# A change to a kernel

A Trainium2 kernel in raw Bass. Each change is traced through the code before it is run; then its result is given, and at the end why.

## The inputs

From the reference program:

~~~python
kernel_name = 'mk_perceiver_d1_seqx_r2_a373e8'
~~~

The reference program's inputs, by name, type and shape:

~~~text
x: float32 [8, 64, 512]
ctx_1024: float32 [8, 1601, 512]
mask_BxS2_if0: int32 [8, 1601]
L0_xattn_Wk: float32 [512, 512]
L0_xattn_bk: float32 [512]
L0_xattn_Wv: float32 [512, 512]
L0_xattn_bv: float32 [512]
L0_xattn_Wq: float32 [512, 512]
L0_xattn_bq: float32 [512]
L0_xattn_Woff: float32 [80, 512]
L0_xattn_boff: float32 [80]
L0_xattn_Wo: float32 [512, 512]
L0_xattn_bo: float32 [512]
L0_attn_log_A: float32 [512]
L0_attn_W_B: float32 [512, 512]
L0_attn_b_B: float32 [512]
L0_attn_W_C: float32 [512, 512]
L0_attn_b_C: float32 [512]
L0_attn_W_D: float32 [512, 512]
L0_attn_b_D: float32 [512]
L0_attn_log_dt: float32 [1]
L0_ffn_router_weight: float32 [16, 512]
L0_ffn_router_bias: float32 [16]
L0_ffn_w_gate: float32 [16, 256, 512]
L0_ffn_w_up: float32 [16, 256, 512]
L0_ffn_w_down: float32 [16, 512, 256]
~~~

## The kernel

This version passes the check below. Parts that the changes do not touch are left out, as marked.

~~~python
from contextlib import ExitStack
import numpy as np
import concourse.bass as bass
from concourse import mybir
P = 128
B, S, D, M = 8, 64, 512, 1601
T = B * S
NT = T // P
KC = D // P
H, NK = 16, 5
HD = D // H
NB = 13
DEAD = 32
E, I = 16, 256
EPS = 1e-5
MAGIC = 12582912.0
ALU = mybir.AluOpType
ACT = mybir.ActivationFunctionType
AX = mybir.AxisListType
F32 = mybir.dt.float32
F16 = mybir.dt.float16
I32 = mybir.dt.int32
C_BOFF, C_REF, C_BQ, C_BB, C_LOGA, C_DT, C_VLD, C_NEGP, C_N = 0, 2, 4, 8, 12, 16, 17, 18, 19
INPUTS = [
    ("x", (T, D), F32), ("ctx", (NB, P, B, KC, P), F32), ("mask", (P, B, 13), I32),
    ("wkv", (P, KC, 2 * D), F32), ("bkv", (1, 2 * D), F32), ("wq", (P, KC, D), F32),
    ("woff", (P, KC, 2, 104), F32), ("cols", (P, C_N), F32), ("loc", (1, T), F32),
    ("sel", (104, 40), F16), ("zsel", (P, 254), F32), ("bsel", (P, 64, P), F16),
    ("ident", (P, P), F32), ("vld", (NB, P, 1), F32), ("wo", (P, 8, D), F32),
    ("rows", (3, D), F32), ("wb", (P, KC, D), F32), ("wc", (P, KC, D), F32),
    ("wd", (P, KC, D), F32), ("rw", (P, KC, E), F32), ("rb", (1, E), F32),
    ("low", (1, 16 + 256), F32), ("wgu", (E, P, KC, 2 * I), F32), ("wdn", (E, P, 2, D), F32),
]
class Queue:
    def __init__(self, sem):
        self.sem, self.n, self.at, self.items, self.last = sem, 0, {}, [], None
    def do(self, fn, mark=None, wait=()):
        if mark:
            self.n += 1
            self.at[mark] = self.n
            self.last = mark
        self.items.append((fn, mark, wait))
def emit(q, eng, queues, dsem):
    seen = {}
    for fn, mark, wait in q.items:
        for w in wait:
            who, what = w.split(".", 1)
            sem, value = (dsem[what], 16) if who == "d" else (queues[who].sem, queues[who].at[what])
            if seen.get((who, what) if who == "d" else who, 0) < value:
                seen[(who, what) if who == "d" else who] = value
                eng.wait_ge(sem, value)
        ins = fn()
        if mark:
            ins.then_inc(q.sem, 1)
def program(nc, io, out):
    with ExitStack() as ctx:
        def sb(name, shape, dt=F32):
            return ctx.enter_context(nc.sbuf_tensor(name, shape, dt))
        def sem(name):
            return ctx.enter_context(nc.semaphore(name))
        acc_r = sb("acc_r", [P, 20480])
# ... lines 62 to 64 left out
        qm_r = sb("qm_r", [P, 4096])
        w_r = sb("w_r", [P, 5120])
        ix = sb("ix", [104, 2 * T])
        rp = sb("rp", [104, 2 * T], F16)
        bkv = sb("bkv", [P, 2 * D])
        sel = sb("sel", [104, 40], F16)
        cols = sb("cols", [P, C_N])
        ident = sb("ident", [P, P])
        mk = sb("mk", [P, B, 13], I32)
        ones = sb("ones", [P, P])
        zsel = sb("zsel", [P, 254])
        st6 = sb("st6", [P, NT, 6])
        st2 = sb("st2", [P, NT, 2])
        rstd = sb("rstd", [P, NT])
        small = sb("small", [P, 64])
        flagi = sb("flagi", [1, 1], I32)
        vcol = sb("vcol", [P, 1])
        tmpg = sb("tmpg", [P, 320])
        rbt = sb("rbt", [P, E])
        lowt = sb("lowt", [P, 272])
        comb = sb("comb", [P, NT, E])
        psum = ctx.enter_context(nc.psum_tensor("psum", [P, 8, 512], F32))
        def bank(i):
            return psum[:, i, :]
        acc = acc_r[:, :].rearrange("p (u c) -> p u c", c=320)
        kv = kv_r[:, :].rearrange("p (b e) -> p b e", b=B)
        wkv = wkv_r[:, :].rearrange("p (k e) -> p k e", k=KC)
        ctxt = ctx_r[:, :].rearrange("p (b k m) -> p b k m", b=B, k=KC)
        qm = qm_r[:, :].rearrange("p (t n) -> p t n", t=8)
        hat = w_r[:, :].rearrange("p (s r n) -> p s r n", s=2, r=10)
        def part(base, off, n):
            return base[:, off:off + n]
        def tile4(base, off):
            return part(base, off, 2048).rearrange("p (k n) -> p k n", k=4)
        xa, xna, xta, wq, qpt = (tile4(acc_r, 2048 * i) for i in range(5))
        woff = part(acc_r, 10240, KC * 208).rearrange("p (k g c) -> p k g c", k=KC, g=2)
        pos = [acc_r[0:104, 11264 + 1024 * i:12288 + 1024 * i] for i in range(4)]
        loct = acc_r[0:104, 15360:15872]
        bsel = kv_r[:, 0:4096].bitcast(F16).rearrange("p (u c) -> p u c", c=P)
        wo = kv_r[:, 4096:8192].rearrange("p (t n) -> p t n", t=8)
        sc = w_r[:, 0:320]
        ex = w_r[:, 320:640]
        mn = w_r[:, 640:704]
        sm = w_r[:, 704:768]
        rc = w_r[:, 768:832]
        at_hi = w_r[:, 1024:1184].bitcast(F16)
        at_lo = w_r[:, 1184:1344].bitcast(F16)
        ctxp = wkv_r[:, :].rearrange("p (t n) -> p t n", t=8)
        xr = tile4(ctx_r, 0)
        rowt = ctx_r[:, 2048:2048 + 3 * D].rearrange("p (r n) -> p r n", r=3)
        wb, wc = tile4(qm_r, 0), tile4(qm_r, 2048)
        wd = tile4(w_r, 2048)
        xn2, xt2, bu, coef, xs, xn3, xt3 = (tile4(acc_r, 2048 * i) for i in range(7))
        abar = small[:, 0:4]
        dtc = small[:, 4:5]
        rw = w_r[:, 0:KC * E].rearrange("p (k e) -> p k e", k=KC)
        silu = acc_r[:, 0:1024]
        hid = acc_r[:, 1024:2048].rearrange("p (i n) -> p i n", i=2)
        NW = 4
        wbufs = [kv_r[:, 0:3072], kv_r[:, 3072:6144], acc_r[:, 14336:17408], acc_r[:, 17408:20480]]
        rt = [acc_r[:, 4096 + 1024 * i:5120 + 1024 * i] for i in range(4)]
        Q = {k: Queue(sem("s_" + k)) for k in "vaps"}
        V, A, PE, SP = Q["v"], Q["a"], Q["p"], Q["s"]
        dsem = {}
        ve, ae, pe, sp = nc.vector, nc.scalar, nc.tensor, nc.sync
        s_out = sem("s_out")
        def load(name, dst, src, wait=()):
            dsem[name] = sem("d_" + name)
            SP.do(lambda: sp.dma_start(dst, src).then_inc(dsem[name], 16), wait=wait)
        auto = [0]
        def v(fn, mark=None, wait=()):
            if mark is None:
                auto[0] += 1
                mark = f"auto{auto[0]}"
            own = ("v." + V.last,) if V.last else ()
            V.do(fn, mark, own + tuple(wait))
        def vi(fn, mark, wait=()):
            V.do(fn, mark, wait)
        load("x", xa, io["x"].rearrange("(m p) d -> p m d", p=P))
        load("cols", cols[:, :], io["cols"])
        load("ident", ident[:, :], io["ident"])
        load("wq", wq, io["wq"])
        load("woff", woff, io["woff"])
        load("mask", mk[:, :, :], io["mask"])
        load("loc", loct, io["loc"].broadcast_to([104, T]))
        load("ctx0", ctxt, io["ctx"][0])
        load("wkv", wkv, io["wkv"])
        load("bkv", bkv[:, :], io["bkv"].broadcast_to([P, 2 * D]))
        load("sel", sel[:, :], io["sel"])
        load("zsel", zsel[:, :], io["zsel"])
        load("rb", rbt[:, :], io["rb"].broadcast_to([P, E]))
        load("low", lowt[:, :], io["low"].broadcast_to([P, 272]))
        def layernorm(tag, src, dst, wait):
            for m in range(NT):
                vi(lambda m=m: ve.bn_stats(st6[:, m, :], src[:, m, :]), f"{tag}.st{m}", wait)
            for m in range(NT):
                vi(lambda m=m: ve.bn_aggr(st2[:, m, :], st6[:, m, :]), f"{tag}.ag{m}", (f"v.{tag}.st{m}",))
            v(lambda: ve.tensor_scalar(rstd[:, :], st2[:, :, 1], EPS, None, ALU.add), f"{tag}.var")
            A.do(lambda: ae.activation(rstd[:, :], rstd[:, :], ACT.Sqrt), f"{tag}.sd", (f"v.{tag}.var",))
            v(lambda: ve.reciprocal(rstd[:, :], rstd[:, :]), f"{tag}.rs", (f"a.{tag}.sd",))
            for m in range(NT):
                vi(lambda m=m: ve.tensor_scalar(dst[:, m, :], src[:, m, :], st2[:, m, 0:1], rstd[:, m:m + 1],
                                                ALU.subtract, ALU.mult), f"{tag}.xn{m}", (f"v.{tag}.rs",))
        def transposed(tag, src, dst, base, wait):
            for k in range(KC):
                for m in range(NT):
                    PE.do(lambda k=k, m=m: pe.transpose(psum[:, base + k, m * P:(m + 1) * P],
                                                        src[:, m, k * P:(k + 1) * P], ident[:, :]),
                          f"{tag}.t{k}" if m == NT - 1 else None,
                          (f"v.{tag}.xn{m}", "d.ident") + tuple(wait))
            for k in range(KC):
                A.do(lambda k=k: ae.activation(dst[:, k, :], bank(base + k), ACT.Copy), f"{tag}.xt{k}",
                     (f"p.{tag}.t{k}",))
        def product(banks, lhs, rhs, n, mark, wait=(), rows=P, cols_=D):
            for k in range(n):
                PE.do(lambda k=k: pe.matmul(banks[0:rows, 0:cols_], lhs(k), rhs(k), start=(k == 0), stop=(k == n - 1)),
                      mark if k == n - 1 else None, wait if k == 0 else ())
        vi(lambda: ve.memset(ones[:, :], 1.0), "ones")
        layernorm("l1", xa, xna, ("d.x",))
# ... lines 184 to 202 left out
        def kv_proj(j):
            b, half = j // 2, j % 2
            product(bank(4 + j % 4), lambda k: ctxt[:, b, k, :], lambda k: wkv[:, k, half * D:(half + 1) * D], KC,
                    f"kv{j}", ("d.ctx0", "d.wkv", f"v.q{j}" if j < 4 else f"v.kv{j - 4}"))
        def kv_evac(j):
            b, half = j // 2, j % 2
            vi(lambda: ve.scalar_tensor_tensor(out=kv[:, b, half * D:(half + 1) * D],
                                               in0=bkv[:, half * D:(half + 1) * D], scalar=cols[:, C_VLD:C_VLD + 1],
                                               in1=bank(4 + j % 4), op0=ALU.mult, op1=ALU.add),
               f"kv{j}", (f"p.kv{j}", "d.bkv", "d.cols"))
# ... lines 213 to 216 left out
        steps = []
        def pstep(fn, mark=None, wait=()):
            steps.append((fn, mark, wait))
        msb = small[0:104, 16:24]
        inv = small[0:104, 24:32]
        def by_batch(ap):
            return ap.unsqueeze(1).unsqueeze(3).broadcast_to([104, 2, B, S])
        def four(ap):
            return ap.rearrange("p (g b q) -> p g b q", g=2, b=B)
        pstep(lambda: ve.tensor_scalar(msb, psum[0:104, 2, 0:B], -1.0, float(M - 1), ALU.mult, ALU.add), "len",
# ... lines 227 to 256 left out
        while steps or evacs:
            for _ in range(3):
                if steps:
                    fn, mark, wait = steps.pop(0)
                    v(fn, mark and "pos." + mark, tuple(wait) + ("d.cols",))
            if evacs and pos_at >= 1 or not steps:
                kv_evac(evacs.pop(0)) if evacs else None
# ... lines 264 to 270 left out
        def head_row(t, r):
            h = 2 * t + r // 5
            return h // 8, (h % 8) * 5 + r % 5
        def spread(t, half, c, slot):
            out_ = []
            for i, r in enumerate(range(*chunks[c])):
                g, row = head_row(t, r)
                out_.append(lambda i=i, g=g, row=row: pe.matmul(
                    psum[:, 2 * slot + i // 2, (i % 2) * 256:(i % 2) * 256 + 256],
                    sel[:, row:row + 1].broadcast_to([104, P]),
                    rp[:, g * T + half * 256:g * T + half * 256 + 256], start=True, stop=True))
            return out_
        def hat_abs(s, c, slot):
            r0, r1 = chunks[c]
            n = (r1 - r0) * 256
            src = psum[:, 2 * slot:2 * slot + 2, :].rearrange("p a n -> p (a n)")[:, 0:n]
            return ae.activation(hat[:, s, r0:r1, :].rearrange("p r n -> p (r n)"), src, ACT.Abs,
                                 bias=cols[:, C_NEGP:C_NEGP + 1])
        def hat_low(s, c):
            w = hat[:, s, chunks[c][0]:chunks[c][1], :]
            return ve.tensor_scalar(w, w, 1.0, 1.0, ALU.min, ALU.subtract)
        def sampled(t, half, bb, s, g):
            b = 4 * half + bb
            out_ = []
            for i in range(2):
                h = 2 * t + i
                out_.append(lambda i=i, h=h: pe.matmul(
                    psum[64 * i:64 * i + 64, g, 0:320], kv[:, b, h * 64:(h + 1) * 64],
                    hat[:, s, 5 * i:5 * i + 5, bb * S:(bb + 1) * S], start=True, stop=True))
            return out_
        def weighed(out_, t, b, g):
            return ve.tensor_tensor(out_.rearrange("p (k q) -> p k q", k=NK),
                                    psum[:, g, 0:320].rearrange("p (k q) -> p k q", k=NK),
                                    qm[:, t, b * S:(b + 1) * S].unsqueeze(1).broadcast_to([P, NK, S]), ALU.mult)
        def pe_spread(n, c):
            t, half = units[n]
            x = 3 * n + c
            fns = spread(t, half, c, x % 2)
            w = ("v.pos.rp", "d.sel", "v.flag") + ((f"a.hat{x - 2}",) if x >= 2 else ("a.l1.xt3",))
            for i, fn in enumerate(fns):
                PE.do(fn, f"sp{x}" if i == len(fns) - 1 else None, w)
        def pe_sample(n):
            t, half = units[n]
            for bb in range(4):
                y = 4 * n + bb
                w = (f"v.low{3 * n + 2}", "v.kv15") + ((f"v.g{y - 4}",) if y >= 4 else ())
                fns = sampled(t, half, bb, n % 2, 4 + y % 4)
                for i, fn in enumerate(fns):
                    PE.do(fn, f"g{y}" if i == 1 else None, w)
        NU = len(units)
# ... lines 321 to 340 left out
        g_ini = sem("g_ini")
        def rest(eng, who, body, first=None, last=None):
            def run():
                val = eng.value_load(flagi[0:1, 0:1], min_val=0, max_val=1)
                with eng.If(val):
                    if first:
                        first()
                    with eng.Fori(1, NB) as j:
                        body(j)
                        if who != "s":
                            eng.sem_inc(g_arr, 1)
                            eng.wait_ge(g_go[who], 1)
                            eng.sem_clear(g_go[who])
                        else:
                            eng.wait_ge(g_arr, 3)
                            for s in g_all:
                                eng.sem_clear(s)
                            for s in g_go.values():
                                eng.sem_inc(s, 1)
            return run
        def rest_sp(j):
            sp.dma_start(ctx_r[:, :], io["ctx"].rearrange("j p b k m -> j p (b k m)")[bass.DynSlice(j, 1), :, :]
                         .rearrange("a p n -> (a p) n")).then_inc(g_d, 16)
            sp.dma_start(vcol[:, :], io["vld"][bass.DynSlice(j, 1), :, :].rearrange("a p n -> (a p) n")).then_inc(g_d, 16)
            sp.wait_ge(g_d, 32)
        def rest_v(j):
            ve.tensor_scalar(t1g, ix[:, :], 66.0, -66.0, ALU.min, ALU.max).then_inc(g_rp, 1)
            ve.wait_ge(g_rp, 1)
            ve.tensor_copy(rp[:, :], t1g).then_inc(g_rp, 1)
            ve.wait_ge(g_rp, 2)
            ve.tensor_tensor(rp[64:104, :], t1g[64:104, :], rp[64:104, :], ALU.subtract).then_inc(g_rp, 1)
            ve.wait_ge(g_rp, 3)
            ve.tensor_scalar(ix[:, :], ix[:, :], -128.0, None, ALU.add).then_inc(g_rp, 1)
# ... lines 374 to 395 left out
        def rest_v_first():
            ve.tensor_scalar(ix[:, :], ix[:, :], float(DEAD + 1 - P - 64), None, ALU.add).then_inc(g_ini, 1)
            ve.wait_ge(g_ini, 1)
        def rest_a(j):
            for n in range(NU):
                for c in range(3):
                    x = 3 * n + c
                    ae.wait_ge(g_sp, x + 1)
                    if n >= 1:
                        ae.wait_ge(g_gp, 4 * n)
                    hat_abs(0, c, x % 2).then_inc(g_hat, 1)
        def rest_p(j):
            pe.wait_ge(g_d, 32)
            for j2 in range(16):
                b, half = j2 // 2, j2 % 2
                if j2 >= 4:
                    pe.wait_ge(g_kvv, j2 - 3)
                for k in range(KC):
                    mm = pe.matmul(bank(4 + j2 % 4), ctxt[:, b, k, :], wkv[:, k, half * D:(half + 1) * D],
                                   start=(k == 0), stop=(k == KC - 1))
                mm.then_inc(g_kvp, 1)
            pe.wait_ge(g_rp, 3)
            pe.wait_ge(g_kvv, 16)
            for n in range(NU):
                t, half = units[n]
                for c in range(3):
                    x = 3 * n + c
                    if x >= 2:
                        pe.wait_ge(g_hat, x - 1)
                    for fn in spread(t, half, c, x % 2):
                        mm = fn()
                    mm.then_inc(g_sp, 1)
                pe.wait_ge(g_low, 3 * n + 3)
                for bb in range(4):
                    y = 4 * n + bb
                    if y >= 4:
                        pe.wait_ge(g_gv, 2 * (y - 3))
                    for fn in sampled(t, half, bb, 0, 4 + y % 4):
                        mm = fn()
                    mm.then_inc(g_gp, 1)
        first_done = ("v.g63", "p.g63", "v.flag")
        SP.do(rest(sp, "s", rest_sp), wait=first_done)
        V.do(rest(ve, "v", rest_v, first=rest_v_first), wait=first_done)
        A.do(rest(ae, "a", rest_a), wait=first_done)
        PE.do(rest(pe, "p", rest_p), wait=first_done)
        vi(lambda: ve.memset(small[0:1, 40:41], 0.0), "rest")
        free = ("v.rest",)
# ... lines 443 to 449 left out
        for u in range(64):
            PE.do(lambda u=u: pe.matmul(psum[:, 0, 0:320], zsel[:, 126 - 2 * u:254 - 2 * u], acc[:, u, :],
                                        start=(u == 0), stop=(u == 63)), "score" if u == 63 else None,
                  ("v.rest", "d.zsel", "a.hat47"))
        def kq(ap):
            return ap.rearrange("p (k q) -> p k q", k=NK)
        def qk(ap):
            return ap.rearrange("p (k q) -> p q k", k=NK)
        def over_k(ap):
            return ap.unsqueeze(1).broadcast_to([P, NK, S])
        v(lambda: ve.tensor_copy(sc, psum[:, 0, 0:320]), None, ("p.score",))
# ... lines 461 to 468 left out
        v(lambda: ve.tensor_tensor(at_lo, ex, at_hi, ALU.subtract), "at")
        for u in range(64):
# ... lines 471 to 476 left out
            if u % 4 == 3:
                v(lambda u=u: ve.tensor_reduce(
                    wkv_r[:, (u - 3) * S:(u + 1) * S].rearrange("p (u q) -> p u q", u=4),
                    acc[:, u - 3:u + 1, :].rearrange("p u (k q) -> p u q k", k=NK), AX.X, ALU.add), f"ctx{u}")
        def add_row(r, dst, wait):
            vi(lambda: ve.tensor_tensor(dst, dst, rowt[:, r, :].unsqueeze(1).broadcast_to([P, NT, D]), ALU.add),
               f"row{r}", wait)
        add_row(0, xr, ("d.x2", "d.rows"))
        for m in range(NT):
# ... lines 486 to 495 left out
        for k in range(KC):
            v(lambda k=k: ve.tensor_copy(coef[:, k, :], abar[:, k:k + 1].broadcast_to([P, T])), None, ("a.abar",))
        v(lambda: ve.memset(coef.rearrange("p k (b t) -> p k b t", b=B)[:, :, :, 0:1], 0.0), "coef")
        for m in range(4):
            product(bank(m), lambda k, m=m: wb[:, k, m * P:(m + 1) * P], lambda k: xt2[:, k, :], KC, f"bu{m}",
                    ("a.l2.xt3", "d.wb", "v.x1.3"))
            v(lambda m=m: ve.tensor_scalar(bu[:, m, :], bank(m), cols[:, C_BB + m:C_BB + m + 1], dtc, ALU.add,
                                           ALU.mult), f"bu{m}", (f"p.bu{m}",))
            v(lambda m=m: ve.tensor_tensor_scan(xs[:, m, :], coef[:, m, :], bu[:, m, :], 0.0, ALU.mult, ALU.add),
              f"xs{m}")
        add_row(1, xr, ("v.l2.xn3",))
        v(lambda: ve.tensor_copy(small[:, 49:50], small[:, 48:49]))
        add_row(2, xr, ("v.row1",))
        for m in range(NT):
            for i in range(2 * KC):
                lhs, w, k = (xt2, wd, i) if i < KC else (xs, wc, i - KC)
                PE.do(lambda m=m, i=i, lhs=lhs, w=w, k=k: pe.matmul(
                    bank(4 + m), lhs[:, k, m * P:(m + 1) * P], w[:, k, :], start=(i == 0), stop=(i == 7)),
                    f"y{m}" if i == 7 else None, ("d.wd", "d.wc") if i < KC else (f"v.xs{k}",))
            v(lambda m=m: ve.tensor_tensor(xr[:, m, :], xr[:, m, :], bank(4 + m), ALU.add), f"x2.{m}", (f"p.y{m}",))
        load("rw", rw, io["rw"], ("v.at", "v.ctx63", "p.av63"))
        for e in range(E):
            w = wbufs[e % NW]
            wait = (f"p.gd{e - NW}",) if e >= NW else (("p.o3", "p.av63") if e < 2 else ("v.ctx63",))
            load(f"wgu{e}", w[:, 0:2048].rearrange("p (k n) -> p k n", k=KC), io["wgu"][e], wait)
            load(f"wdn{e}", w[:, 2048:3072].rearrange("p (i n) -> p i n", i=2), io["wdn"][e], wait)
        layernorm("l3", xr, xn3, ("v.x2.3",))
        transposed("l3", xn3, xt3, 0, ("v.bu3",))
        for m in range(NT):
            for k in range(KC):
                PE.do(lambda m=m, k=k: pe.matmul(psum[:, 4, m * E:(m + 1) * E], xt3[:, k, m * P:(m + 1) * P],
                                                 rw[:, k, :], start=(k == 0), stop=(k == 3)),
                      "route" if m == 3 and k == 3 else None, ("a.l3.xt3", "d.rw", "v.x2.3"))
        s0, s1, s2, s3 = rt
        scr = s0[:, 0:64]
        cho = s0[:, 64:128]
        prs = s0[:, 128:144 + 80]
        grp = s0[:, 256:272]
        gsel = s0[:, 272:288]
        mch = s0[:, 320:384]
        msel = s0[:, 384:448]
        wsum = s0[:, 448:452]
        A.do(lambda: ae.activation(scr, psum[:, 4, 0:64], ACT.Sigmoid), "scr", ("p.route", "v.xs3"))
        v(lambda: ve.tensor_tensor(cho.rearrange("p (m e) -> p m e", m=NT), scr.rearrange("p (m e) -> p m e", m=NT),
                                   rbt[:, :].unsqueeze(1).broadcast_to([P, NT, E]), ALU.add), None,
          ("a.scr", "d.rb", "p.y3"))
        c4 = cho.rearrange("p (g i) -> p g i", i=4)
        pr = s0[:, 128:224].rearrange("p (g j) -> p g j", j=6)
# ... lines 544 to 546 left out
        v(lambda: ve.tensor_reduce(grp, pr, AX.X, ALU.max))
        def ranked(val, n, rows, low, gt, ge, out_, keep):
            vv = val.rearrange("p (r i) -> p r i", i=n)
            other = vv.unsqueeze(2).broadcast_to([P, rows, n, n])
            mine = vv.unsqueeze(3).broadcast_to([P, rows, n, n])
            g4 = gt.rearrange("p (r i j) -> p r i j", r=rows, i=n)
            e4 = ge.rearrange("p (r i j) -> p r i j", r=rows, i=n)
            g3 = gt.rearrange("p (r c) -> p r c", r=rows)
            e3 = ge.rearrange("p (r c) -> p r c", r=rows)
            lw = low.unsqueeze(1).broadcast_to([P, rows, n * n])
            v(lambda: ve.tensor_tensor(g4, other, mine, ALU.is_gt))
            v(lambda: ve.tensor_tensor(e4, other, mine, ALU.is_equal))
            v(lambda: ve.tensor_tensor(e3, e3, lw, ALU.mult))
            v(lambda: ve.tensor_tensor(gt, gt, ge, ALU.add))
            v(lambda: ve.tensor_reduce(out_, g4, AX.X, ALU.add))
            v(lambda: ve.tensor_scalar(out_, out_, float(keep), None, ALU.is_lt))
        vi(lambda: ve.memset(small[:, 50:51], 0.0), "lowok", ("d.low",))
        ranked(grp, 4, NT, lowt[:, 0:16], s1[:, 0:64], s1[:, 64:128], gsel, 2)
        g3 = gsel.unsqueeze(2).broadcast_to([P, 16, 4])
        m3 = mch.rearrange("p (g i) -> p g i", i=4)
        v(lambda: ve.tensor_tensor(m3, c4, g3, ALU.mult))
        v(lambda: ve.tensor_scalar(gsel, gsel, 1.0, 1e9, ALU.subtract, ALU.mult))
        v(lambda: ve.tensor_tensor(m3, m3, g3, ALU.add))
        ranked(mch, E, NT, lowt[:, 16:272], s2, s3, msel, 4)
        v(lambda: ve.tensor_tensor(msel, msel, scr, ALU.mult))
        v(lambda: ve.tensor_reduce(wsum, msel.rearrange("p (m e) -> p m e", m=NT), AX.X, ALU.add))
        v(lambda: ve.tensor_scalar(wsum, wsum, 1e-20, None, ALU.add))
        v(lambda: ve.reciprocal(wsum, wsum))
        v(lambda: ve.tensor_scalar(wsum, wsum, 2.5, None, ALU.mult))
        v(lambda: ve.tensor_tensor(comb[:, :, :], msel.rearrange("p (m e) -> p m e", m=NT),
                                   wsum.unsqueeze(2).broadcast_to([P, NT, E]), ALU.mult), "comb")
        def weights(e):
            w = wbufs[e % NW]
            return w[:, 0:2048].rearrange("p (k n) -> p k n", k=KC), w[:, 2048:3072].rearrange("p (i n) -> p i n", i=2)
        def gate_up(e):
            gu, _ = weights(e)
            for i in range(4):
                product(bank(i), lambda k, i=i: gu[:, k, i * P:(i + 1) * P], lambda k: xt3[:, k, :], KC, f"gu{e}.{i}",
                        (f"d.wgu{e}",) + ((f"v.h{e - 1}",) if e else ("a.l3.xt3",)))
        def hidden(e):
            A.do(lambda: ae.activation(silu, psum[:, 0:2, :].rearrange("p a n -> p (a n)"), ACT.Silu), f"si{e}",
                 (f"p.gu{e}.1",) + ((f"v.h{e - 1}",) if e else ("p.l2.t3", "p.y3", "v.x2.3")))
            vi(lambda: ve.tensor_tensor(hid.rearrange("p i n -> p (i n)"), silu,
                                        psum[:, 2:4, :].rearrange("p a n -> p (a n)"), ALU.mult), f"h{e}",
               (f"a.si{e}", f"p.gu{e}.3") + ((f"p.gd{e - 1}",) if e else ("v.comb",)))
        def down(e):
            _, dn = weights(e)
            for m in range(NT):
                product(bank(4 + m), lambda k, m=m: hid[:, k, m * P:(m + 1) * P], lambda k: dn[:, k, :], 2,
                        f"gd{e}" if m == NT - 1 else f"gd{e}.{m}",
                        (f"d.wdn{e}", f"v.h{e}", f"v.e{e - 1}.{m}" if e else "a.scr"))
        def add_expert(e):
            for m in range(NT):
                vi(lambda m=m: ve.scalar_tensor_tensor(out=xr[:, m, :], in0=bank(4 + m), scalar=comb[:, m, e:e + 1],
                                                       in1=xr[:, m, :], op0=ALU.mult, op1=ALU.add), f"e{e}.{m}",
                   (f"p.gd{e}" if m == NT - 1 else f"p.gd{e}.{m}", f"v.e{e - 1}.{m}" if e else "v.comb"))
        gate_up(0)
        hidden(0)
        for e in range(E):
            down(e)
            if e + 1 < E:
                gate_up(e + 1)
            add_expert(e)
            if e + 1 < E:
                hidden(e + 1)
        for m in range(NT):
            SP.do(lambda m=m: sp.dma_start(out.rearrange("(m p) d -> p m d", p=P)[:, m, :], xr[:, m, :])
                  .then_inc(s_out, 16), wait=(f"v.e{E - 1}.{m}",))
        SP.do(lambda: sp.wait_ge(s_out, 16 * NT))
        block = ctx.enter_context(nc.Block())
        @block.sync
        def _(eng):
            emit(SP, eng, Q, dsem)
        @block.vector
        def _(eng):
            emit(V, eng, Q, dsem)
        @block.scalar
        def _(eng):
            emit(A, eng, Q, dsem)
        @block.tensor
        def _(eng):
            emit(PE, eng, Q, dsem)
def laid_out(a):
    def kt(w):
        return np.ascontiguousarray(w.T.reshape(KC, P, w.shape[0]).transpose(1, 0, 2))
    f = np.float32
    c = a["ctx_1024"]
    ring = np.zeros((B, NB * P, D), c.dtype)
    ring[:, 0:DEAD] = c[:, M - DEAD:]
    ring[:, DEAD + 1:M + 1] = c[:, :M - DEAD]
    ctx = ring.reshape(B, NB, P, KC, P).transpose(1, 4, 0, 3, 2)
    mask = np.zeros((B, P * 13), a["mask_BxS2_if0"].dtype)
    mask[:, :M] = a["mask_BxS2_if0"]
    wk, wv = a["L0_xattn_Wk"], a["L0_xattn_Wv"]
    wkv = np.stack([wk.reshape(H, HD, D), wv.reshape(H, HD, D)], 1).reshape(2 * D, D)
    bkv = np.stack([a["L0_xattn_bk"].reshape(H, HD), a["L0_xattn_bv"].reshape(H, HD)], 1).reshape(1, 2 * D)
    woff = np.zeros((2, 104, D), f)
    boff = np.zeros((2, 104), f)
    ref = np.zeros((2, 104), f)
    for g in range(2):
        for o in (0, 64):
            woff[g, o:o + 40] = a["L0_xattn_Woff"][40 * g:40 * g + 40]
            boff[g, o:o + 40] = a["L0_xattn_boff"][40 * g:40 * g + 40]
            ref[g, o:o + 40] = np.tile(np.arange(NK) - 3, 8)
# ... lines 651 to 669 left out
    for u in range(64):
        bsel[2 * u, u, 32:64] = 1
        bsel[2 * u + 1, u, 96:128] = 1
    wo = np.zeros((P, 8, D), f)
    wot = a["L0_xattn_Wo"].T.reshape(8, 2, HD, D)
    wo[32:64] = wot[:, 0].transpose(1, 0, 2)
    wo[96:128] = wot[:, 1].transpose(1, 0, 2)
    low4 = (np.arange(4)[None, :] < np.arange(4)[:, None]).astype(f)
    low16 = (np.arange(16)[None, :] < np.arange(16)[:, None]).astype(f)
    wg, wu = a["L0_ffn_w_gate"], a["L0_ffn_w_up"]
    wgu = np.concatenate([wg, wu], 1).transpose(0, 2, 1).reshape(E, KC, P, 2 * I).transpose(0, 2, 1, 3)
    wdn = a["L0_ffn_w_down"].transpose(0, 2, 1).reshape(E, 2, P, D).transpose(0, 2, 1, 3)
    return {
        "x": a["x"].reshape(T, D), "ctx": ctx, "mask": mask.reshape(B, P, 13).transpose(1, 0, 2), "wkv": kt(wkv),
        "bkv": bkv, "wq": kt(a["L0_xattn_Wq"]),
        "woff": woff.transpose(2, 0, 1).reshape(KC, P, 2, 104).transpose(1, 0, 2, 3), "cols": cols,
        "loc": np.tile(np.arange(S), B).astype(f)[None], "sel": sel, "zsel": zsel, "bsel": bsel,
        "ident": np.eye(P, dtype=f), "vld": vld, "wo": wo,
        "rows": np.stack([a["L0_xattn_bo"], a["L0_attn_b_C"], a["L0_attn_b_D"]]), "wb": kt(a["L0_attn_W_B"]),
        "wc": kt(a["L0_attn_W_C"]), "wd": kt(a["L0_attn_W_D"]), "rw": kt(a["L0_ffn_router_weight"]),
        "rb": a["L0_ffn_router_bias"][None], "low": np.concatenate([low4.ravel(), low16.ravel()])[None],
        "wgu": wgu, "wdn": wdn,
    }
def kernel(**inputs):
    import concourse.bacc as _bacc
    from concourse import mybir as _mybir
    from concourse.bass_utils import run_bass_kernel_spmd as _run
    nc = _bacc.Bacc("TRN2", target_bir_lowering=False, num_devices=1)
    data = laid_out({k: np.asarray(v) for k, v in inputs.items()})
    arrays, io = {}, {}
    for name, shape, dt in INPUTS:
        a = np.ascontiguousarray(data[name])
        assert a.shape == shape, (name, a.shape)
        arrays[f"in_{name}"] = a
        io[name] = nc.dram_tensor(f"in_{name}", shape, dt, kind="ExternalInput").ap()
    out = nc.dram_tensor("out_0", (T, D), F32, kind="ExternalOutput").ap()
    program(nc, io, out)
    r = _run(nc, [arrays], core_ids=[0])
    return r.results[0]["out_0"].reshape(B, S, D)
~~~

## The check

Each version is built for the chip and then run in the instruction-level simulator with its race detector on. The run must end, and the outputs must be finite and agree with the reference within bounds. A version can fail by a data race, a semaphore race, a deadlock, NaN or inf, wrong values, a read of memory that it has not written, or a refusal by the build. The simulator fills memory that was never written with NaN and refuses most reads of bytes that still belong to an earlier tile.

## Change 1, to the kernel above

~~~diff
--- before.py
+++ after.py
@@ -29,7 +29,8 @@
     ("ident", (P, P), F32), ("vld", (NB, P, 1), F32), ("wo", (P, 8, D), F32),
     ("rows", (3, D), F32), ("wb", (P, KC, D), F32), ("wc", (P, KC, D), F32),
     ("wd", (P, KC, D), F32), ("rw", (P, KC, E), F32), ("rb", (1, E), F32),
-    ("low", (1, 16 + 256), F32), ("wgu", (E, P, KC, 2 * I), F32), ("wdn", (E, P, 2, D), F32),
+    ("low", (1, 16 + 256), F32), ("ltri", (P, P), F32), ("iota", (1, T), F16),
+    ("tokc", (P, 5), F32), ("wgu", (E, P, KC, 2 * I), F32), ("wdn", (E, P, 2, D), F32),
 ]
 class Queue:
     def __init__(self, sem):
@@ -83,6 +84,9 @@
         rbt = sb("rbt", [P, E])
         lowt = sb("lowt", [P, 272])
         comb = sb("comb", [P, NT, E])
+        tokc = sb("tokc", [P, 5])
+        cnt = sb("cnt", [1, E], I32)
+        rows8 = sb("rows8", [P, 8], I32)
         psum = ctx.enter_context(nc.psum_tensor("psum", [P, 8, 512], F32))
         def bank(i):
             return psum[:, i, :]
@@ -118,15 +122,30 @@
         abar = small[:, 0:4]
         dtc = small[:, 4:5]
         rw = w_r[:, 0:KC * E].rearrange("p (k e) -> p k e", k=KC)
-        silu = acc_r[:, 0:1024]
-        hid = acc_r[:, 1024:2048].rearrange("p (i n) -> p i n", i=2)
+        xh = acc_r[:, 0:1024].bitcast(F16).rearrange("p (m d) -> p m d", m=NT)
+        xl = acc_r[:, 1024:2048].bitcast(F16).rearrange("p (m d) -> p m d", m=NT)
+        iota = acc_r[:, 2048:2304].bitcast(F16)
+        picks = [acc_r[:, 2304 + 256 * i:2560 + 256 * i].bitcast(F16).rearrange("p (m s) -> p m s", m=NT)
+                 for i in range(2)]
+        xg = acc_r[:, 3072:3584]
+        ltri = acc_r[:, 3584:3712]
+        ys = [acc_r[:, 8192 + 512 * i:8704 + 512 * i] for i in range(4)]
+        silu = w_r[:, 512:768]
+        hid = w_r[:, 768:1024]
+        hidt = w_r[:, 1024:1280]
+        rh = w_r[:, 1280:1408].bitcast(F16).rearrange("p (m e c) -> p m e c", m=NT, e=E)
+        posm = w_r[:, 1408:1472]
+        selc = w_r[:, 1472:1552].rearrange("p (m e) -> p m e", m=5)
+        lst = w_r[:, 1552:1556]
+        pad = w_r[:, 1556:1557]
+        wcol = w_r[:, 1557:1558]
         NW = 4
         wbufs = [kv_r[:, 0:3072], kv_r[:, 3072:6144], acc_r[:, 14336:17408], acc_r[:, 17408:20480]]
         rt = [acc_r[:, 4096 + 1024 * i:5120 + 1024 * i] for i in range(4)]
-        Q = {k: Queue(sem("s_" + k)) for k in "vaps"}
-        V, A, PE, SP = Q["v"], Q["a"], Q["p"], Q["s"]
+        Q = {k: Queue(sem("s_" + k)) for k in "vapsg"}
+        V, A, PE, SP, GP = Q["v"], Q["a"], Q["p"], Q["s"], Q["g"]
         dsem = {}
-        ve, ae, pe, sp = nc.vector, nc.scalar, nc.tensor, nc.sync
+        ve, ae, pe, sp, gp = nc.vector, nc.scalar, nc.tensor, nc.sync, nc.gpsimd
         s_out = sem("s_out")
         def load(name, dst, src, wait=()):
             dsem[name] = sem("d_" + name)
@@ -154,6 +173,7 @@
         load("zsel", zsel[:, :], io["zsel"])
         load("rb", rbt[:, :], io["rb"].broadcast_to([P, E]))
         load("low", lowt[:, :], io["low"].broadcast_to([P, 272]))
+        load("tokc", tokc[:, :], io["tokc"])
         def layernorm(tag, src, dst, wait):
             for m in range(NT):
                 vi(lambda m=m: ve.bn_stats(st6[:, m, :], src[:, m, :]), f"{tag}.st{m}", wait)
@@ -514,11 +534,6 @@
                     f"y{m}" if i == 7 else None, ("d.wd", "d.wc") if i < KC else (f"v.xs{k}",))
             v(lambda m=m: ve.tensor_tensor(xr[:, m, :], xr[:, m, :], bank(4 + m), ALU.add), f"x2.{m}", (f"p.y{m}",))
         load("rw", rw, io["rw"], ("v.at", "v.ctx63", "p.av63"))
-        for e in range(E):
-            w = wbufs[e % NW]
-            wait = (f"p.gd{e - NW}",) if e >= NW else (("p.o3", "p.av63") if e < 2 else ("v.ctx63",))
-            load(f"wgu{e}", w[:, 0:2048].rearrange("p (k n) -> p k n", k=KC), io["wgu"][e], wait)
-            load(f"wdn{e}", w[:, 2048:3072].rearrange("p (i n) -> p i n", i=2), io["wdn"][e], wait)
         layernorm("l3", xr, xn3, ("v.x2.3",))
         transposed("l3", xn3, xt3, 0, ("v.bu3",))
         for m in range(NT):
@@ -568,51 +583,200 @@
         v(lambda: ve.tensor_scalar(gsel, gsel, 1.0, 1e9, ALU.subtract, ALU.mult))
         v(lambda: ve.tensor_tensor(m3, m3, g3, ALU.add))
         ranked(mch, E, NT, lowt[:, 16:272], s2, s3, msel, 4)
+        sel0 = selc[:, 4, :]
+        m3e = msel.rearrange("p (m e) -> p m e", m=NT)
+        v(lambda: ve.memset(selc[:, 0, :], 0.0), None, ("p.y3", "p.bu3", "v.xs3"))
+        for m in range(NT):
+            v(lambda m=m: ve.tensor_tensor(selc[:, m + 1, :], selc[:, m, :], m3e[:, m, :], ALU.add),
+              "selc" if m == NT - 1 else None)
+        PE.do(lambda: pe.matmul(psum[:, 4, 64:128], ltri, msel, start=True, stop=False), None, ("v.selc", "d.ltri"))
+        PE.do(lambda: pe.matmul(psum[:, 4, 64:128], ones[:, :], selc[:, 0:4, :].rearrange("p m e -> p (m e)"),
+                                start=False, stop=True))
+        PE.do(lambda: pe.matmul(psum[:, 5, 0:E], ones[:, :], sel0, start=True, stop=True), "before")
+        v(lambda: ve.scalar_tensor_tensor(out=posm, in0=psum[:, 4, 64:128], scalar=1.0, in1=msel, op0=ALU.add,
+                                          op1=ALU.mult), None, ("p.before",))
+        v(lambda: ve.tensor_scalar(posm, posm, -1.0, None, ALU.add))
+        v(lambda: ve.tensor_copy(cnt[0:1, :], psum[0:1, 5, 0:E]), "cnt")
         v(lambda: ve.tensor_tensor(msel, msel, scr, ALU.mult))
         v(lambda: ve.tensor_reduce(wsum, msel.rearrange("p (m e) -> p m e", m=NT), AX.X, ALU.add))
         v(lambda: ve.tensor_scalar(wsum, wsum, 1e-20, None, ALU.add))
         v(lambda: ve.reciprocal(wsum, wsum))
         v(lambda: ve.tensor_scalar(wsum, wsum, 2.5, None, ALU.mult))
-        v(lambda: ve.tensor_tensor(comb[:, :, :], msel.rearrange("p (m e) -> p m e", m=NT),
-                                   wsum.unsqueeze(2).broadcast_to([P, NT, E]), ALU.mult), "comb")
+        v(lambda: ve.tensor_tensor(comb[:, :, :], m3e, wsum.unsqueeze(2).broadcast_to([P, NT, E]), ALU.mult), "comb")
+        v(lambda: ve.memset(rh[:, :, :, 3:4], 0.0))
+        v(lambda: ve.tensor_copy(rh[:, :, :, 0], tokc[:, 0:NT].unsqueeze(2).broadcast_to([P, NT, E])), None,
+          ("d.tokc",))
+        v(lambda: ve.tensor_copy(rh[:, :, :, 1], comb[:, :, :]))
+        v(lambda: ve.tensor_tensor(rh[:, :, :, 2], comb[:, :, :], rh[:, :, :, 1], ALU.subtract), "rh")
+        pD, pR, pG, pY, vP, vW, vX, vH, aX, aS, aT, aY, gS = (
+            sem("t_" + n) for n in ("pd", "pr", "pg", "py", "vp", "vw", "vx", "vh", "ax", "as", "at", "ay", "gs"))
+        gdma = [[sem(f"t_gd{e}_{i}") for i in range(NT)] for e in range(E)]
         def weights(e):
             w = wbufs[e % NW]
             return w[:, 0:2048].rearrange("p (k n) -> p k n", k=KC), w[:, 2048:3072].rearrange("p (i n) -> p i n", i=2)
-        def gate_up(e):
+        def tiles(eng, own, per, head, tail):
+            def run():
+                n = [eng.value_load(cnt[0:1, e:e + 1], min_val=0, max_val=T) for e in range(E)]
+                head()
+                for e in range(E):
+                    per(e, 0)
+                    def level(i):
+                        if i == NT:
+                            tail(e, NT - 1)
+                            return
+                        with eng.If(n[e] > P * i):
+                            per(e, i)
+                            level(i + 1)
+                        with eng.Else():
+                            tail(e, i - 1)
+                            for s, k, lag in own:
+                                eng.wait_ge(s, k * (4 * e + i - lag))
+                            for s, k, lag in own:
+                                eng.sem_inc(s, k * (NT - i))
+                    level(1)
+            return run
+        def none(*_):
+            pass
+        def pe_rows(e, i):
+            pe.wait_ge(vH, 4 * e + i)
+            for c in range(2):
+                tr = pe.transpose(psum[:, 2, c * P:(c + 1) * P], hid[:, c * P:(c + 1) * P], ident[:, :])
+            tr.then_inc(pR, 1)
+        def pe_down(e, i, dn):
+            pe.wait_ge(aT, 4 * e + i)
+            for c in range(2):
+                mm = pe.matmul(bank(4), hidt[:, c * P:(c + 1) * P], dn[:, c, :], start=(c == 0), stop=(c == 1))
+            mm.then_inc(pY, 1)
+        def pe_tile(e, i):
+            t = 4 * e + i
+            first = t == 0
+            pk = picks[i % 2]
+            pe.wait_ge(vP, t + 1)
+            pe.wait_ge(vX, t)
+            pe.wait_ge(aX, t)
+            pe.wait_ge(vW, 4 * t)
+            for m in range(NT):
+                pe.matmul(psum[:, 1, 0:4], pk[:, m, :], rh[:, m, e, :], start=(m == 0), stop=(m == NT - 1))
+            for k in range(KC):
+                for j, part_ in enumerate((xh, xl)):
+                    for m in range(NT):
+                        mm = pe.matmul(psum[:, 5 * (k // 2), (k % 2) * P:(k % 2 + 1) * P], part_[:, m, k * P:(k + 1) * P], pk[:, m, :],
+                                       start=(j == 0 and m == 0), stop=(j == 1 and m == NT - 1))
+            mm.then_inc(pD, 1)
+            if not first:
+                pe_rows(e, i)
             gu, _ = weights(e)
-            for i in range(4):
-                product(bank(i), lambda k, i=i: gu[:, k, i * P:(i + 1) * P], lambda k: xt3[:, k, :], KC, f"gu{e}.{i}",
-                        (f"d.wgu{e}",) + ((f"v.h{e - 1}",) if e else ("a.l3.xt3",)))
-        def hidden(e):
-            A.do(lambda: ae.activation(silu, psum[:, 0:2, :].rearrange("p a n -> p (a n)"), ACT.Silu), f"si{e}",
-                 (f"p.gu{e}.1",) + ((f"v.h{e - 1}",) if e else ("p.l2.t3", "p.y3", "v.x2.3")))
-            vi(lambda: ve.tensor_tensor(hid.rearrange("p i n -> p (i n)"), silu,
-                                        psum[:, 2:4, :].rearrange("p a n -> p (a n)"), ALU.mult), f"h{e}",
-               (f"a.si{e}", f"p.gu{e}.3") + ((f"p.gd{e - 1}",) if e else ("v.comb",)))
-        def down(e):
-            _, dn = weights(e)
+            if i == 0:
+                pe.wait_ge(dsem[f"wgu{e}"], 16)
+            pe.wait_ge(vX, t + 1)
+            pe.wait_ge(aX, t + 1)
+            for k in range(KC):
+                mm = pe.matmul(bank(3), xg[:, k * P:(k + 1) * P], gu[:, k, :], start=(k == 0), stop=(k == KC - 1))
+            mm.then_inc(pG, 1)
+            if not first:
+                before = e if i else e - 1
+                pe.wait_ge(dsem[f"wdn{before}"], 16)
+                pe_down(e, i, weights(before)[1])
+        def pe_end():
+            pe_rows(E, 0)
+            pe.wait_ge(dsem[f"wdn{E - 1}"], 16)
+            pe_down(E, 0, weights(E - 1)[1])
+        def v_tile(e, i):
+            t = 4 * e + i
+            pk = picks[i % 2]
+            ve.wait_ge(pD, max(t - 1, 0) if i else t)
             for m in range(NT):
-                product(bank(4 + m), lambda k, m=m: hid[:, k, m * P:(m + 1) * P], lambda k: dn[:, k, :], 2,
-                        f"gd{e}" if m == NT - 1 else f"gd{e}.{m}",
-                        (f"d.wdn{e}", f"v.h{e}", f"v.e{e - 1}.{m}" if e else "a.scr"))
-        def add_expert(e):
-            for m in range(NT):
-                vi(lambda m=m: ve.scalar_tensor_tensor(out=xr[:, m, :], in0=bank(4 + m), scalar=comb[:, m, e:e + 1],
-                                                       in1=xr[:, m, :], op0=ALU.mult, op1=ALU.add), f"e{e}.{m}",
-                   (f"p.gd{e}" if m == NT - 1 else f"p.gd{e}.{m}", f"v.e{e - 1}.{m}" if e else "v.comb"))
-        gate_up(0)
-        hidden(0)
-        for e in range(E):
-            down(e)
-            if e + 1 < E:
-                gate_up(e + 1)
-            add_expert(e)
-            if e + 1 < E:
-                hidden(e + 1)
+                op = ve.tensor_scalar(pk[:, m, :], iota[:, i * P:(i + 1) * P], posm[:, m * E + e:m * E + e + 1], None,
+                                      ALU.is_equal)
+            op.then_inc(vP, 1)
+            ve.wait_ge(pD, t + 1)
+            ve.wait_ge(pG, t)
+            ve.tensor_copy(xg[:, 256:512], psum[:, 5, 0:256]).then_inc(vX, 1)
+            ve.wait_ge(gS, max(4 * (e - 1), 0))
+            ve.tensor_copy(lst, psum[:, 1, 0:4]).then_inc(vW, 1)
+            ve.wait_ge(vW, 4 * t + 1)
+            ve.tensor_scalar(pad, lst[:, 0:1], 0.0, tokc[:, 4:5], ALU.is_equal, ALU.mult).then_inc(vW, 1)
+            ve.tensor_tensor(wcol, lst[:, 1:2], lst[:, 2:3], ALU.add).then_inc(vW, 1)
+            ve.wait_ge(vW, 4 * t + 3)
+            j = 4 * (e % 2) + i
+            ve.scalar_tensor_tensor(out=rows8[:, j:j + 1], in0=lst[:, 0:1], scalar=-1.0, in1=pad, op0=ALU.add,
+                                    op1=ALU.add).then_inc(vW, 1)
+            ve.wait_ge(aS, t + 1)
+            ve.wait_ge(pR, t)
+            ve.scalar_tensor_tensor(out=hid, in0=silu, scalar=wcol, in1=psum[:, 3, 256:512], op0=ALU.mult,
+                                    op1=ALU.mult).then_inc(vH, 1)
+        def a_rows(e, i):
+            ae.wait_ge(pR, 4 * e + i)
+            ae.activation(hidt, psum[:, 2, 0:256], ACT.Copy).then_inc(aT, 1)
+        def a_down(e, i, y, ready):
+            ae.wait_ge(pY, 4 * e + i)
+            ae.wait_ge(gS, ready)
+            ae.activation(y, bank(4), ACT.Copy).then_inc(aY, 1)
+        def a_before(e, i):
+            if i == 0:
+                a_down(e, i, ys[2 + (e - 1) % 2], max(4 * (e - 2), 0))
+            else:
+                a_down(e, i, ys[(i - 1) % 2], 4 * e if i <= 2 else 4 * e + i - 2)
+        def a_tile(e, i):
+            t = 4 * e + i
+            ae.wait_ge(pD, t + 1)
+            ae.wait_ge(pG, t)
+            ae.activation(xg[:, 0:256], psum[:, 0, 0:256], ACT.Copy).then_inc(aX, 1)
+            if t:
+                a_rows(e, i)
+            ae.wait_ge(pG, t + 1)
+            ae.wait_ge(vH, t)
+            ae.activation(silu, psum[:, 3, 0:256], ACT.Silu).then_inc(aS, 1)
+            if t:
+                a_before(e, i)
+        def a_end():
+            a_rows(E, 0)
+            a_before(E, 0)
+        def g_scatter(y, e, i):
+            j = 4 * (e % 2) + i
+            gp.indirect_dma_start(out, bass.IndirectOffsetOnAxis(rows8[:, j:j + 1].bitcast(mybir.dt.uint32), 0), y,
+                                  None, bounds_check=T + P - 1, oob_is_err=True,
+                                  compute_op=ALU.add).then_inc(gdma[e][i], 16)
+            gp.wait_ge(gdma[e][i], 16)
+            gp.sem_inc(gS, 1)
+        def g_tile(e, i):
+            if i:
+                gp.wait_ge(aY, 4 * e + i)
+                gp.wait_ge(vW, 4 * (4 * e + i))
+                g_scatter(ys[(i - 1) % 2], e, i - 1)
+        def g_tail(e, last):
+            gp.wait_ge(aY, 4 * (e + 1))
+            gp.wait_ge(vW, 4 * (4 * e + last + 1))
+            g_scatter(ys[2 + e % 2], e, last)
         for m in range(NT):
             SP.do(lambda m=m: sp.dma_start(out.rearrange("(m p) d -> p m d", p=P)[:, m, :], xr[:, m, :])
-                  .then_inc(s_out, 16), wait=(f"v.e{E - 1}.{m}",))
-        SP.do(lambda: sp.wait_ge(s_out, 16 * NT))
+                  .then_inc(s_out, 16), wait=(f"v.x2.{m}",))
+        SP.do(lambda: sp.dma_start(out.rearrange("(m p) d -> p m d", p=P)[:, NT, :], xr[:, 0, :])
+              .then_inc(s_out, 16))
+        load("ltri", ltri, io["ltri"], ("p.y3",))
+        load("iota", iota, io["iota"].broadcast_to([P, T]), ("p.y3",))
+        for e in range(E):
+            w = wbufs[e % NW]
+            wait = () if e >= NW else (("p.o3", "p.av63") if e < 2 else ("v.ctx63",))
+            if e >= NW:
+                SP.do(lambda e=e: sp.wait_ge(pY, 4 * (e - NW + 1)))
+            load(f"wgu{e}", w[:, 0:2048].rearrange("p (k n) -> p k n", k=KC), io["wgu"][e], wait)
+            load(f"wdn{e}", w[:, 2048:3072].rearrange("p (i n) -> p i n", i=2), io["wdn"][e], wait)
+        A.do(lambda: ae.activation(xh.rearrange("p m d -> p (m d)"), xn3.rearrange("p m d -> p (m d)"), ACT.Copy),
+             "xh", ("v.l3.xn3", "p.y3"))
+        v(lambda: ve.tensor_tensor(xl.rearrange("p m d -> p (m d)"), xn3.rearrange("p m d -> p (m d)"),
+                                   xh.rearrange("p m d -> p (m d)"), ALU.subtract), "xl", ("a.xh", "p.y3"))
+        V.do(tiles(ve, [(vP, 1, 0), (vW, 4, 0), (vX, 1, 0), (vH, 1, 0)], v_tile, none, none),
+             wait=("v.xl", "d.iota"))
+        A.do(tiles(ae, [(aX, 1, 0), (aS, 1, 0), (aT, 1, 1), (aY, 1, 1)], a_tile, none, none), wait=("v.cnt", "a.xh", "v.xl"))
+        A.do(a_end)
+        PE.do(tiles(pe, [(pD, 1, 0), (pG, 1, 0), (pR, 1, 1), (pY, 1, 1)], pe_tile, none, none),
+              wait=("v.xl", "a.xh", "v.cnt"))
+        PE.do(pe_end)
+        GP.do(lambda: gp.wait_ge(s_out, 16 * (NT + 1)))
+        GP.do(tiles(gp, [(gS, 1, 0)], g_tile, none, g_tail), wait=("v.cnt",))
+        SP.do(lambda: sp.wait_ge(s_out, 16 * (NT + 1)))
+        SP.do(lambda: sp.wait_ge(gS, 4 * E))
         block = ctx.enter_context(nc.Block())
         @block.sync
         def _(eng):
@@ -626,6 +790,9 @@
         @block.tensor
         def _(eng):
             emit(PE, eng, Q, dsem)
+        @block.gpsimd
+        def _(eng):
+            emit(GP, eng, Q, dsem)
 def laid_out(a):
     def kt(w):
         return np.ascontiguousarray(w.T.reshape(KC, P, w.shape[0]).transpose(1, 0, 2))
@@ -688,6 +855,8 @@
         "rows": np.stack([a["L0_xattn_bo"], a["L0_attn_b_C"], a["L0_attn_b_D"]]), "wb": kt(a["L0_attn_W_B"]),
         "wc": kt(a["L0_attn_W_C"]), "wd": kt(a["L0_attn_W_D"]), "rw": kt(a["L0_ffn_router_weight"]),
         "rb": a["L0_ffn_router_bias"][None], "low": np.concatenate([low4.ravel(), low16.ravel()])[None],
+        "ltri": (p[:, None] < p[None, :]).astype(f), "iota": np.arange(T).astype(np.float16)[None],
+        "tokc": np.concatenate([p[:, None] + P * np.arange(NT)[None] + 1, p[:, None] + T + 1], 1).astype(f),
         "wgu": wgu, "wdn": wdn,
     }
 def kernel(**inputs):
@@ -702,7 +871,7 @@
         assert a.shape == shape, (name, a.shape)
         arrays[f"in_{name}"] = a
         io[name] = nc.dram_tensor(f"in_{name}", shape, dt, kind="ExternalInput").ap()
-    out = nc.dram_tensor("out_0", (T, D), F32, kind="ExternalOutput").ap()
+    out = nc.dram_tensor("out_0", (T + P, D), F32, kind="ExternalOutput").ap()
     program(nc, io, out)
     r = _run(nc, [arrays], core_ids=[0])
-    return r.results[0]["out_0"].reshape(B, S, D)
+    return r.results[0]["out_0"][0:T].reshape(B, S, D)
~~~

### Trace

1. Diff in order.
   - INPUTS gains `ltri`, `iota`, `tokc`.
   - SBUF gains `tokc`, `cnt`, `rows8`.
   - Views over `acc_r` (`xh`, `xl`, `iota`, `picks`, `xg`, `ltri`, `ys`) and over `w_r` (`silu`, `hid`, `hidt`, `rh`, `posm`, `selc`, `lst`, `pad`, `wcol`).
   - A fifth queue, GpSimd, is added, with the `tokc` load.
   - Weight loads move after the output stores. Slot and count arithmetic uses banks 4 and 5.
   - The dense expert loop becomes `tiles` with If/Else on four streams' worth of semaphores: banks 0/5 gather, 1 list, 2 transpose, 3 gate/up, 4 down.
   - Accumulating scatters go into `out`, now T+P rows. `laid_out` adds three arrays.

2. Sizes. `xh` is 1024 fp32 columns, so 2048 fp16 = 4·512. `iota` is 256 columns = 512 fp16. Each pick is 512 fp16 = 4·128. `rh` is 128 columns = 256 fp16 = 4·16·4. `selc` is 80 = 5·16. The new tensors add about 116 bytes per partition, so space is not a concern.

3. Are old bytes still live under the views? `xh`/`xl` cover `xn2` (0:2048); `iota`, `picks`, `xg`, `ltri` lie in `xt2` (2048:4096), whose last readers are the `y` matmuls. The loads wait on `p.y3`, `xh` and `xl` wait on `p.y3`, and V and A reach the tiles after `xl`. `ys` (8192:10240) covers `xs`, also read by `y`. `xn3` at 10240 is untouched. `w_r` 512:1558 is clear of `rw` (0:64) and `wd` (2048 on), and the `selc` memset waits on `p.y3`. The old `at_hi`/`at_lo` bytes were consumed before the later stages. Closed.

4. Slots. `selc[:, 0]` is 0 and `selc[:, m+1]` adds `msel` of m, so the first four are exclusive sums and the fifth the total. `ltri[q,p] = q<p` adds lower partitions. Bank 4 columns 64:128 start with start=True, then accumulate. That clears bits for the whole bank but leaves data; columns 0:64 were already read by `scr`. `posm` becomes pos, or -1 if unselected. `msel` is overwritten by scores only after `p.before`. `cnt` is copied from bank 5, and PE waits on `v.cnt` before reusing bank 5. Closed.

5. Does PE overwrite a PSUM bank still being read? For tile t, `pe.wait_ge(vX, t)`, `aX >= t` and `vW >= 4t` cover banks 5, 0 and 1 (the lst copy is the first of four vW increments). Chunks: `5 * (k // 2)` puts k=0,1 in bank 0 and k=2,3 in bank 5. Each group completes before the next start clears bits, so no partial sum is lost. ACT reads bank 0 and V reads bank 5, so they never share a bank.
   - Bank 3: gate/up of t follows `pe_rows`, which waits `vH >= t`. V's `hid` itself waits `aS >= t+1`, so the two readers are ordered too.
   - Bank 2: `pe_rows` of t+1 follows `pe_down` of t, which waited `aT >= t`.
   - Bank 4: `pe_down` of t+1 waits `aT >= t+1`, and that ACT copy is behind the `a_down` of t on a queue the Trainium skill's page "PSUM — Partial Sum Buffer" calls strict FIFO.

6. SBUF reuse. `xg` writes wait `pG >= t`; `hid` waits `pR >= t`; `silu` waits `vH >= t`; `hidt` is rewritten after `pR >= t`, whose transposes are behind the previous down product, and matmuls complete in program order. Picks: tile (1,0), t=4, waits pD≥4; (1,1), t=5, waits pD≥4 and uses picks[1], last read at t≤3; (1,2), t=6, waits pD≥5, picks[0] last read at t=4. Correct.
   V's own chain: `lst` is waited at 4t+1, `pad` and `wcol` at 4t+3.

7. Do the skipped-tile counts agree? Take e=1 with 150 tokens, so tiles 4 and 5 run and level 2 takes Else. V waits vP≥6, vW≥24 and adds 2 and 8: 8 and 32. ACT has aT=5, since tile 0 makes none; lag 1 waits for 5 and adds 2: 7. Tile t=8 then brings aT to 8. pR, pY and aY follow likewise. With four tiles no Else runs and the counts are already 4e+4, or 4e+3 for lagged ones. Last expert: `pe_end`, `a_end` bring the lagged ones to 64. Each Else waits for its own increments first, so a jump cannot stand in for unfinished work.

8. Scatter. `g_tile(e,i)` waits aY≥4e+i, which the Else jump (to 4e+3) cannot fake because tile i does run. `g_tail` waits aY≥4(e+1), made only by the down copy at (e+1,0) or `a_end`. gS reaches 4e+i, then 4e+4. ys reuse: i=1,2 wait 4e; i=3 waits 4e+1, which covers tile 0's scatter from ys[0]; i=0 alternates ys[2], ys[3] and waits 4(e-2). `rows8` alternates eight columns and V waits gS≥4(e-1). Closed.

9. Can these waits form a cycle? At (e,1) ACT waits gS≥4e; that needs aY≥4e, set by ACT at (e,0), and vW from e-1. V at e needs only e-2 scatters. PE tile t: vP, then vH of t-1, then vX/aX of t, then aT of t; ACT issues aX, aT, aS, then the down copy, in matching order. SP waits pY≥4(e-3) before buffer reuse, and PE raises it at tile (e-3,0), whose weights were loaded earlier. No cycle.

10. Weight buffers: wgu of expert 4 overwrites buffer 0 after pY≥4, the down product of expert 0's last tile. The Else leaves pY at 3. First loads keep their old waits.

11. Output. Pad slots have `lst`=0, so row = -1 + p+513 = p+512, unique; real rows are token indices, exact in fp16. The bound 639 holds. The page "DMA: Bandwidth & Descriptors" in the Trainium skill wants indices unique within one DMA and a wait between accumulates: each scatter waits on its own semaphore. GpSimd first waits s_out≥80, covering all five stores, pad rows included. Stores wait on `x2`, and `xr` is no longer modified afterwards.

12. Operands. Every V instruction has at most one PSUM input; GpSimd touches no PSUM; casting scatters do not arise (fp32 throughout). Semaphores: about 80 more, with a prior count near 75. `p` in `laid_out` is defined in a left-out line, if 1-D; no guess. Whether 16 loaded values fit registers, the Trainium skill does not say.

13. Weighing: no fault was found. The riskiest access is the reuse of `ys` by ACT against scatters, closed by `ae.wait_ge(gS, ready)`. The remaining doubt is builder limits. The forecast is a pass.

Verdict before the run: it passes the check (chance of passing: 77 in 100).

### Result

The version passed the check.

## Why change 1 passed

A near version failed with a data race:

~~~text
PsumBankConflict: PSUM bank conflict (core 0): DVE READ(psum) and the earlier Activation READ(psum) both use PSUM bank 0, partitions 0-31, and nothing orders them: the earlier instruction is Activation instruction #86 and engine DVE is only synchronized with Activation instructions through #85.
Prior Instruction I-3748 : ACT Activation wait:S[t_pg]>=0 out=[dt.float32@acc_r_set+3072:[[20480, 128], [1, 256]]] in=[dt.float32@psum_set:[[4096, 128], [1, 256]], 0, 1, 0] func=ActivationFunctionType.Copy  update:S[t_ax]++1
[cut]
~~~

From that version to this one:

~~~diff
--- before.py
+++ after.py
@@ -611,5 +611,5 @@
         pD, pR, pG, pY, vP, vW, vX, vH, aX, aS, aT, aY, gS = (
             sem("t_" + n) for n in ("pd", "pr", "pg", "py", "vp", "vw", "vx", "vh", "ax", "as", "at", "ay", "gs"))
-        gdma = sem("t_gdma")
+        gdma = [[sem(f"t_gd{e}_{i}") for i in range(NT)] for e in range(E)]
         def weights(e):
             w = wbufs[e % NW]
@@ -661,5 +661,5 @@
                 for j, part_ in enumerate((xh, xl)):
                     for m in range(NT):
-                        mm = pe.matmul(psum[:, 0, k * P:(k + 1) * P], part_[:, m, k * P:(k + 1) * P], pk[:, m, :],
+                        mm = pe.matmul(psum[:, 5 * (k // 2), (k % 2) * P:(k % 2 + 1) * P], part_[:, m, k * P:(k + 1) * P], pk[:, m, :],
                                        start=(j == 0 and m == 0), stop=(j == 1 and m == NT - 1))
             mm.then_inc(pD, 1)
@@ -680,4 +680,5 @@
         def pe_end():
             pe_rows(E, 0)
+            pe.wait_ge(dsem[f"wdn{E - 1}"], 16)
             pe_down(E, 0, weights(E - 1)[1])
         def v_tile(e, i):
@@ -691,5 +692,5 @@
             ve.wait_ge(pD, t + 1)
             ve.wait_ge(pG, t)
-            ve.tensor_copy(xg[:, 256:512], psum[:, 0, 256:512]).then_inc(vX, 1)
+            ve.tensor_copy(xg[:, 256:512], psum[:, 5, 0:256]).then_inc(vX, 1)
             ve.wait_ge(gS, max(4 * (e - 1), 0))
             ve.tensor_copy(lst, psum[:, 1, 0:4]).then_inc(vW, 1)
@@ -736,7 +737,6 @@
             gp.indirect_dma_start(out, bass.IndirectOffsetOnAxis(rows8[:, j:j + 1].bitcast(mybir.dt.uint32), 0), y,
                                   None, bounds_check=T + P - 1, oob_is_err=True,
-                                  compute_op=ALU.add).then_inc(gdma, 16)
-            gp.wait_ge(gdma, 16)
-            gp.sem_clear(gdma)
+                                  compute_op=ALU.add).then_inc(gdma[e][i], 16)
+            gp.wait_ge(gdma[e][i], 16)
             gp.sem_inc(gS, 1)
         def g_tile(e, i):
~~~

The place that could most easily have broken is the gathered-token evacuation, where ACT and DVE each copy half of the gather result with nothing ordering the two reads. In the near version both halves lay in one bank: the product wrote `psum[:, 0, k * P:(k + 1) * P]`, ACT read `psum[:, 0, 0:256]` and DVE read `psum[:, 0, 256:512]`. The message names that pair's ACT side (the copy to `acc_r` at 3072, `update:S[t_ax]++1`) and a DVE read of bank 0; the DVE instruction's own line is cut, but the `xg[:, 256:512]` copy is the only read of bank 0 in `v_tile`, whose other PSUM reads are of banks 1 and 3. Disjoint columns did not help.

This version writes chunks k=2,3 to bank 5 through `psum[:, 5 * (k // 2), ...]`, and DVE reads `psum[:, 5, 0:256]`, so the two engines never share a bank there. PE refills both only after `pe.wait_ge(vX, t)` and `pe.wait_ge(aX, t)`. Bank 3, also read by both, is ordered: DVE waits `aS >= t + 1`, ACT waits `vH >= t`.

The rule comes from the message and from the Trainium skill's page "PSUM — Partial Sum Buffer", which counts read against read on one bank and quadrant as a collision. The other differing lines, one semaphore per scatter and the added `wdn` wait in `pe_end`, were not reached by that message; their need is not run.

On a chip. No chip run of this version is shown, and a pass in the simulator leaves that open.

The trace in hindsight. Step 5 decided it: "ACT reads bank 0 and V reads bank 5, so they never share a bank" is exactly the near version's fault, closed, and it also orders bank 3's two readers. Step 6's "picks[1], last read at t≤3" recounts correctly: pD≥4 covers t=0 to 3. Step 7's 8, 32, 7 and 8 recount correctly. Step 11's s_out≥80 is 16·5. 

Step 12 left open whether sixteen loaded values fit and the left-out `p` in `laid_out`, and only estimated the semaphore total; the pass settles these for the build and simulator. The semaphore count near 75 rested partly on left-out lines.

To carry over. When a change splits the evacuation of one PSUM result between ACT and DVE with no wait between them, check that the halves lie in different banks (or quadrants), since even two reads of disjoint columns in one bank collide.
